# Hand-synchronised Bass kernel for group norm, sign, depthwise 3x3 binary convolution and residual add, using banded FP8 matmuls over a three-slot image pipeline

A Trainium2 kernel in raw Bass, reviewed for correctness before it was run.

## The reference

~~~python
import numpy as np
import jax
import jax.numpy as jnp
def _softmax(x, axis=-1):
    return jax.nn.softmax(x, axis=axis)
def _gelu(x):
    return jax.nn.gelu(x, approximate=True)
def _silu(x):
    return jax.nn.silu(x)
def _sigmoid(x):
    return jax.nn.sigmoid(x)
def _layernorm(x, axis=-1, eps=1e-5):
    m = jnp.mean(x, axis=axis, keepdims=True)
    v = jnp.var(x, axis=axis, keepdims=True)
    return (x - m) / jnp.sqrt(v + eps)
def _scatter_add(tgt, idx, src, axis=0):
    return tgt.at[idx].add(src)
def _segment_sum(src, seg, n):
    return jax.ops.segment_sum(src, seg, n)
kernel_name = 'mk_conv_preact_d1_conv_nhwc256_5f45c2'
def setup_inputs(seed: int = 0):
    np.random.seed(seed)
    _w = jnp.asarray
    def _rec_inputs():
        import jax
        import jax.numpy as jnp
        _gk = jax.random.key(seed)
        x = -8.268e-05 + 0.9999 * jax.random.normal(jax.random.fold_in(_gk, 1), (16, 112, 112, 256), jnp.float32)
        return x
    x = _rec_inputs()
    def _L0_conv_setup():
        import jax, jax.numpy as jnp
        import numpy as np
        @jax.custom_vjp
        def ste_sign(x):
            return jnp.where(x >= 0, jnp.ones((), x.dtype), -jnp.ones((), x.dtype))
        def _ste_fwd(x):
            return (ste_sign(x), x)
        def _ste_bwd(x, g):
            return (g * (jnp.abs(x) <= 1).astype(g.dtype),)
        ste_sign.defvjp(_ste_fwd, _ste_bwd)
        key = jax.random.key(seed)
        k1, k2 = jax.random.split(key)
        x = jax.random.normal(k1, (16, 112, 112, 256), dtype=jnp.float32)
        kernel = jax.random.normal(k2, (3, 3, 256, 1), dtype=jnp.float32) * 0.1
        return {'x': x, 'kernel': kernel}
    _L0_conv_all = _L0_conv_setup()
    _L0_conv_in = {k: v for k, v in _L0_conv_all.items() if k in ('kernel', )}
    del _L0_conv_all
    return {
        "x": x,
        "L0_conv_kernel": _L0_conv_in["kernel"],
    }
def reference(x, L0_conv_kernel):
    import jax
    import jax.numpy as jnp
    def _L0_conv_ref(x, kernel):
        import jax, jax.numpy as jnp
        import numpy as np
        @jax.custom_vjp
        def ste_sign(x):
            return jnp.where(x >= 0, jnp.ones((), x.dtype), -jnp.ones((), x.dtype))
        def _ste_fwd(x):
            return (ste_sign(x), x)
        def _ste_bwd(x, g):
            return (g * (jnp.abs(x) <= 1).astype(g.dtype),)
        ste_sign.defvjp(_ste_fwd, _ste_bwd)
        xq = ste_sign(x)
        kq = ste_sign(kernel)
        kh, kw, C, mult = kernel.shape
        rhs = kq.reshape(kh, kw, 1, C * mult)
        out = jax.lax.conv_general_dilated(xq, rhs, window_strides=(1, 1), padding='SAME', feature_group_count=C, dimension_numbers=('NHWC', 'HWIO', 'NHWC'))
        return out
    def _gn(v, G=32, eps=1e-5):
        B_, H_, W_, C_ = v.shape
        g = v.reshape(B_, H_, W_, G, C_ // G)
        m = jnp.mean(g, axis=(1, 2, 4), keepdims=True)
        s = jnp.var(g, axis=(1, 2, 4), keepdims=True)
        return ((g - m) / jnp.sqrt(s + eps)).reshape(v.shape)
    def _ln_c(v, eps=1e-6):
        m = jnp.mean(v, axis=-1, keepdims=True)
        s = jnp.var(v, axis=-1, keepdims=True)
        return (v - m) / jnp.sqrt(s + eps)
    def _ln_t(v, eps=1e-5):
        m = jnp.mean(v, axis=-1, keepdims=True)
        s = jnp.var(v, axis=-1, keepdims=True)
        return (v - m) / jnp.sqrt(s + eps)
    def _to_tokens(v):
        B_, H_, W_, C_ = v.shape
        return v.reshape(B_, H_ * W_, C_)
    def _from_tokens(t, like):
        return t.reshape(like.shape)
    x = x + _L0_conv_ref(_gn(x), L0_conv_kernel)
    return x
_drawn_inputs = setup_inputs
def setup_inputs(seed=0):
    import zlib
    import numpy as np
    out = dict(_drawn_inputs(seed))
    spreads = {}
    factors = {}
    for name, (base, spread) in spreads.items():
        noise = np.random.default_rng([zlib.crc32(name.encode()), seed]).standard_normal(out[name].shape)
        drawn = base * np.exp(spread * noise) if base else spread * noise
        out[name] = jnp.asarray(drawn.astype(out[name].dtype))
    for name, factor in factors.items():
        out[name] = (out[name] * factor).astype(out[name].dtype)
    return out
~~~

## The kernel

A first version; none has passed the check yet.

The kernel keeps image rows on 112 partitions and streams 32 units (one half of the channels of one image) through three SBUF slots. ScalarE sums each group, a small fp32 matmul turns the sums into means on every partition, and VectorE writes the sign of `x - mean` as ±0.5 in FP8. TensorE runs the depthwise convolution as 24 banded 112-row matmuls per group, with ±2 weights built from a periodic pattern and a band mask, and VectorE adds the result into the slot before it is stored. Means are issued a few groups ahead, and the next unit's first quad is issued from the tail of the current unit, so that the engines overlap across units.

~~~python
from contextlib import ExitStack
import concourse.bass as bass
from concourse import mybir
F32 = mybir.dt.float32
BF16 = mybir.dt.bfloat16
FP8 = mybir.dt.float8e4
U8 = mybir.dt.uint8
U32 = mybir.dt.uint32
ALU = mybir.AluOpType
ACT = mybir.ActivationFunctionType
IMAGES, H, W, C = 16, 112, 112, 256
TAPS = 3
GC = 8
HALVES = 2
HC = C // HALVES
GROUPS = HC // GC
UNITS = HALVES * IMAGES
SLOTS = 3
CHUNKS = 8
CW = W // CHUNKS
QUAD = 4
QUADS = GROUPS // QUAD
MEAN_LEAD = 3
LEAD = 2
SIGN_BUFS = 4
CONV_BUFS = 2
MATS = TAPS * GC
FULL = 128
GROUP_BYTES = MATS * H + FULL - H
PERIOD = 8
def conv_preact(nc: bass.Bass, x: bass.AP, kern: bass.AP, out: bass.AP):
    kern_rows = kern.rearrange("a b c m -> a (b c m)")
    TC = TAPS * C
    with ExitStack() as ctx:
        def sb(name, shape, dt):
            return ctx.enter_context(nc.sbuf_tensor(name, shape, dt))
        def sem(name):
            return ctx.enter_context(nc.semaphore(name))
        slots = sb("slots", [H, SLOTS, W, HC], F32)
        bands = sb("bands", [H, GROUPS * GROUP_BYTES], FP8)
        pattern = sb("pattern", [H, C // GC, MATS, PERIOD], FP8)
        signs = sb("signs", [H, SIGN_BUFS, W + 2, GC], FP8)
        sums = sb("sums", [H, SLOTS, GROUPS], F32)
        averager = sb("averager", [H, H], F32)
        in_band = sb("in_band", [H, H], F32)
        mask = sb("mask", [H, H], U8)
        conv = [ctx.enter_context(nc.psum_tensor(f"conv{i}", [FULL, GC, FULL], F32))
                for i in range(CONV_BUFS)]
        means = [ctx.enter_context(nc.psum_tensor(f"means{q}", [H, 512], F32))
                 for q in range(2)]
        unread = sb("unread", [H, 2, W, GC], U8)
        loaded = [sem(f"loaded{s}") for s in range(SLOTS)]
        stored = [[sem(f"stored{s}_{j}") for j in range(CHUNKS)] for s in range(SLOTS)]
        taps_cleared = sem("taps_cleared")
        taps_loaded = sem("taps_loaded")
        averager_ready = sem("averager_ready")
        borders_ready = sem("borders_ready")
        mask_step = sem("mask_step")
        pads_ready = sem("pads_ready")
        pattern_step = sem("pattern_step")
        bands_ready = sem("bands_ready")
        sums_ready = sem("sums_ready")
        means_ready = sem("means_ready")
        signs_ready = sem("signs_ready")
        conv_ready = sem("conv_ready")
        added = sem("added")
        taps = bands[:, 0:PERIOD * TC * 4].bitcast(F32).rearrange("p (x j) -> p x j", x=PERIOD)
        band_words = bands[:, :].bitcast(U32).rearrange("p (g n) -> p g n", g=GROUPS)
        pattern_words = pattern[:, :, :, :].rearrange("p g m b -> p g (m b)").bitcast(U32)
        mask_words = mask[:, :].bitcast(U32)
        PW = PERIOD // 4
        block = ctx.enter_context(nc.Block())
        def dram_chunk(t, u, j):
            half, image = u // IMAGES, u % IMAGES
            if isinstance(u, int):
                return t[image, :, j * CW:(j + 1) * CW, half * HC:(half + 1) * HC]
            return t[bass.ds(image, 1), :, j * CW:(j + 1) * CW,
                     bass.ds(half * HC, HC)].rearrange("a h w c -> (a h) w c")
        @block.sync
        def _(sp):
            def load(u, slot, j):
                sp.dma_start(slots[:, slot, j * CW:(j + 1) * CW, :],
                             dram_chunk(x, u, j)).then_inc(loaded[slot], 16)
            def store(u, slot, j):
                sp.dma_start(dram_chunk(out, u, j),
                             slots[:, slot, j * CW:(j + 1) * CW, :]).then_inc(stored[slot][j], 16)
            def turn(u, slot, round_, refill):
                sp.wait_ge(added, GROUPS * (u + 1))
                for j in range(CHUNKS + 2):
                    if j < CHUNKS:
                        store(u, slot, j)
                    if refill and j >= 2:
                        sp.wait_ge(stored[slot][j - 2], 16 * (round_ + 1))
                        load(u + SLOTS, slot, j - 2)
            for u in range(SLOTS):
                for j in range(CHUNKS):
                    load(u, u, j)
            refills = UNITS - SLOTS
            rounds = refills // SLOTS
            with sp.Fori(0, rounds) as r:
                for s in range(SLOTS):
                    turn(r * SLOTS + s, s, r, True)
            for u in range(rounds * SLOTS, UNITS):
                turn(u, u % SLOTS, u // SLOTS, u < refills)
            for s in range(SLOTS):
                for j in range(CHUNKS):
                    sp.wait_ge(stored[s][j], 16 * len(range(s, UNITS, SLOTS)))
        @block.gpsimd
        def _(pool):
            nc.gpsimd.memset(averager[:, :], 1.0 / (H * W * GC)).then_inc(averager_ready, 1)
            nc.gpsimd.memset(in_band[:, :], 255.0).then_inc(mask_step, 1)
            pool.wait_ge(mask_step, 1)
            nc.gpsimd.affine_select(out=in_band[:, :], in_=in_band[:, :], compare_op=ALU.is_ge,
                                    fill=0.0, base=1, pattern=[[1, H]],
                                    channel_multiplier=-1).then_inc(mask_step, 1)
            pool.wait_ge(mask_step, 2)
            nc.gpsimd.affine_select(out=in_band[:, :], in_=in_band[:, :], compare_op=ALU.is_ge,
                                    fill=0.0, base=1, pattern=[[-1, H]],
                                    channel_multiplier=1).then_inc(mask_step, 1)
            pool.wait_ge(mask_step, 3)
            nc.gpsimd.tensor_copy(mask[:, :], in_band[:, :]).then_inc(mask_step, 1)
            for b in range(SIGN_BUFS):
                nc.gpsimd.memset(signs[:, b, 0, :], 0.0)
                nc.gpsimd.memset(signs[:, b, W + 1, :], 0.0).then_inc(borders_ready, 1)
        @block.scalar
        def _(act):
            act.wait_ge(taps_cleared, 1)
            for r in range(PERIOD):
                for dh in range(TAPS):
                    place = (r + 1 - dh) % PERIOD
                    act.dma_start(taps[r:H:PERIOD, place, :],
                                  kern_rows[dh:dh + 1, :].to_broadcast([H // PERIOD, TC])
                                  ).then_inc(taps_loaded, 16)
            def unit_sums(u, slot, round_, after_first=True):
                act.wait_ge(loaded[slot], 16 * CHUNKS * (round_ + 1))
                for g in range(GROUPS):
                    if after_first or g >= 2:
                        act.wait_ge(sums_ready, u * GROUPS + g - 1)
                    nc.scalar.activation(unread[:, g % 2, :, :],
                                         slots[:, slot, :, g * GC:(g + 1) * GC], ACT.Copy,
                                         accum_out=sums[:, slot, g:g + 1]).then_inc(sums_ready, 1)
            for u in range(SLOTS):
                unit_sums(u, u, 0, after_first=u > 0)
            with act.Fori(1, UNITS // SLOTS) as r:
                for s in range(SLOTS):
                    unit_sums(r * SLOTS + s, s, r)
            for u in range(UNITS // SLOTS * SLOTS, UNITS):
                unit_sums(u, u % SLOTS, u // SLOTS)
        @block.tensor
        def _(pe):
            pe.wait_ge(averager_ready, 1)
            pe.wait_ge(borders_ready, SIGN_BUFS)
            pe.wait_ge(pads_ready, 1)
            def unit_means(u, slot, q):
                pe.wait_ge(sums_ready, u * GROUPS + QUAD * (q + 1))
                nc.tensor.matmul(means[q % 2][:, 0:QUAD], averager[:, :],
                                 sums[:, slot, q * QUAD:(q + 1) * QUAD],
                                 start=True, stop=True).then_inc(means_ready, 1)
            def unit(u, slot, after_first=True, last=False):
                half = u // IMAGES
                for g in range(GROUPS):
                    n = u * GROUPS + g
                    if g % QUAD == QUAD - MEAN_LEAD:
                        if g < GROUPS - MEAN_LEAD:
                            unit_means(u, slot, g // QUAD + 1)
                        elif not last:
                            unit_means(u + 1, (slot + 1) % SLOTS, 0)
                    pe.wait_ge(bands_ready, half * GROUPS + g + 1)
                    pe.wait_ge(signs_ready, n + 1)
                    if after_first or g >= CONV_BUFS:
                        pe.wait_ge(added, n + 1 - CONV_BUFS)
                    pe.nop(nofuse=True)
                    for c in range(GC):
                        for dw in range(TAPS):
                            at = g * GROUP_BYTES + (dw * GC + c) * H
                            last = nc.tensor.matmul(conv[g % CONV_BUFS][:, c, 0:W],
                                                    bands[:, at:at + FULL],
                                                    signs[:, g % SIGN_BUFS, dw:dw + W, c],
                                                    start=dw == 0, stop=dw == TAPS - 1)
                    last.then_inc(conv_ready, 1)
            unit_means(0, 0, 0)
            unit(0, 0, after_first=False)
            lead = (UNITS - 2) // SLOTS * SLOTS
            with pe.Fori(0, lead // SLOTS) as r:
                for s in range(SLOTS):
                    unit(r * SLOTS + s + 1, (s + 1) % SLOTS)
            for u in range(lead + 1, UNITS):
                unit(u, u % SLOTS, last=u == UNITS - 1)
        @block.vector
        def _(dve):
            nc.vector.memset(taps[:, :, :], 0.0).then_inc(taps_cleared, 1)
            dve.wait_ge(taps_loaded, 16 * PERIOD * TAPS)
            nc.vector.tensor_scalar(taps[:, :, :], taps[:, :, :], 0.0, 4.0,
                                    ALU.is_ge, ALU.mult).then_inc(pattern_step, 1)
            dve.wait_ge(pattern_step, 1)
            for dw in range(TAPS):
                nc.vector.tensor_scalar(
                    pattern[:, :, dw * GC:(dw + 1) * GC, :],
                    taps[:, :, dw * C:(dw + 1) * C].rearrange("p x (g c) -> p g c x", c=GC),
                    2.0, None, ALU.subtract, saturate=False).then_inc(pattern_step, 1)
            dve.wait_ge(pattern_step, 1 + TAPS)
            pads = band_words[:, :, MATS * H // 4:]
            nc.vector.memset(pads, 0).then_inc(pads_ready, 1)
            dve.wait_ge(mask_step, 4)
            def build(half, g):
                dst = band_words[:, g, 0:MATS * H // 4].rearrange("p (m a b) -> p m a b",
                                                                  m=MATS, b=PW)
                src = pattern_words[:, half * GROUPS + g, :].rearrange("p (m b) -> p m b", b=PW)
                src = src.unsqueeze(2).to_broadcast([H, MATS, H // PERIOD, PW])
                msk = mask_words.rearrange("p (a b) -> p a b", b=PW)
                msk = msk.unsqueeze(1).to_broadcast([H, MATS, H // PERIOD, PW])
                nc.vector.tensor_tensor(dst, msk, src, ALU.bitwise_and).then_inc(bands_ready, 1)
            def sign(u, slot, g):
                if g % QUAD == 0:
                    dve.wait_ge(means_ready, u * QUADS + g // QUAD + 1)
                    dve.nop(nofuse=True)
                nc.vector.tensor_scalar(signs[:, g % SIGN_BUFS, 1:W + 1, :],
                                        slots[:, slot, :, g * GC:(g + 1) * GC],
                                        means[g // QUAD % 2][:, g % QUAD:g % QUAD + 1], 0.5,
                                        ALU.is_ge, ALU.subtract,
                                        saturate=False).then_inc(signs_ready, 1)
            def add(u, slot, g):
                dve.wait_ge(conv_ready, u * GROUPS + g + 1)
                here = slots[:, slot, :, g * GC:(g + 1) * GC]
                nc.vector.tensor_tensor(here, here,
                                        conv[g % CONV_BUFS][0:H, :, 0:W].rearrange("p c w -> p w c"),
                                        ALU.add).then_inc(added, 1)
            def unit(u, slot, build_now=False, build_next=False, last=False):
                for g in range(GROUPS):
                    ahead = g + LEAD
                    if ahead < GROUPS:
                        if build_now:
                            build(0, ahead)
                        sign(u, slot, ahead)
                    elif not last:
                        sign(u + 1, (slot + 1) % SLOTS, ahead - GROUPS)
                    add(u, slot, g)
                    if build_next:
                        build(1, g)
            for g in range(LEAD):
                build(0, g)
                sign(0, 0, g)
            unit(0, 0, build_now=True)
            first = IMAGES - 1
            loops = (first - 1) // SLOTS
            with dve.Fori(0, loops) as r:
                for s in range(SLOTS):
                    unit(r * SLOTS + (s + 1), (s + 1) % SLOTS)
            for u in range(loops * SLOTS + 1, first + 1):
                unit(u, u % SLOTS, build_next=u == first)
            loops = (UNITS - 1 - IMAGES) // SLOTS
            with dve.Fori(0, loops) as r:
                for s in range(SLOTS):
                    unit(r * SLOTS + (IMAGES + s), (IMAGES + s) % SLOTS)
            for u in range(IMAGES + loops * SLOTS, UNITS):
                unit(u, u % SLOTS, last=u == UNITS - 1)
def kernel(x, L0_conv_kernel):
    import numpy as np
    import concourse.bacc as bacc
    from concourse.bass_utils import run_bass_kernel_spmd
    nc = bacc.Bacc("TRN2", target_bir_lowering=False, num_devices=1, dynamic_dma_scratch_size=1024)
    arrays = {"x_dram": np.ascontiguousarray(x), "kern_dram": np.ascontiguousarray(L0_conv_kernel)}
    ins = [nc.dram_tensor(n, a.shape, mybir.dt.from_np(a.dtype), kind="ExternalInput").ap()
           for n, a in arrays.items()]
    out = nc.dram_tensor("out_dram", x.shape, F32, kind="ExternalOutput").ap()
    conv_preact(nc, *ins, out)
    r = run_bass_kernel_spmd(nc, [arrays], core_ids=[0])
    return r.results[0]["out_dram"]
~~~

## The check

The check is the build for the chip, then a run in the instruction-level simulator with its race detector on. The run must end, and the outputs must be finite and agree with the reference within bounds. The ways it can end:

A. it passes
B. a data race: two accesses to the same memory (SBUF, PSUM or DRAM) that nothing orders, a PSUM bank conflict among them
C. a semaphore race: a wait that different increments can meet, or an increment or clear that is not ordered with a wait and can change what the wait sees
D. deadlock or hang: instructions wait on each other for ever, whether the build finds the cycle, the simulator stops, or the run times out
E. NaN or inf turns up in an output or on the way
F. wrong values: finite, but they differ from the reference by more than the check allows
G. a read of memory that was never written or still holds another tile's data, or an access out of bounds
H. the build refuses the kernel: no space, an operand or instruction that the hardware rules do not allow, or a check of the builder such as low-precision accumulation
I. the chip stops the program with an error

## The review, before the run

**Mean production against mean waits (highest risk).** VectorE's `sign` waits `means_ready >= u * QUADS + g // QUAD + 1` whenever `g % QUAD == 0`. TensorE must therefore produce four means per unit. Quads 1, 2 and 3 come from `unit_means(u, slot, g // QUAD + 1)` at g = 1, 5 and 9. Quad 0 of the next unit comes at g = 13, under `elif not last:`.

In TensorE's `unit`, `last` is a boolean parameter, but the inner loop rebinds it: `last = nc.tensor.matmul(...)`. The result is then used in `last.then_inc(conv_ready, 1)`. From the end of g = 0 the name holds an instruction object. At g = 13 `not last` is false unless that object defines falsy truth, which nothing suggests. So `unit_means(u + 1, (slot + 1) % SLOTS, 0)` is never emitted, in the straight-line calls or in the `Fori` body.

Counts for the first unit:
- `means_ready` reaches 4: the explicit `unit_means(0, 0, 0)` plus g = 1, 5, 9.
- VectorE at unit 0, g = 14 calls `sign(1, 1, 0)` and waits for 5. It has done 16 signs and 14 adds.
- TensorE finishes conv 14 and 15 (`added >= 13` and `>= 14` hold). It then enters unit 1, g = 0 and waits `signs_ready >= 17`, which is at 16. Its next mean, quad 1 of unit 1, sits behind that wait.
- SP waits `added >= 16`, which is at 14. ScalarE finishes the sums of units 1 and 2, then waits for the second load of slot 0.

No engine can move. VectorE's own `unit` also has a `last` parameter, but it never rebinds it.

**Means banks.** Quad q is written at g = 4q−3. By then TensorE has waited for sign 4q−4, so quad q−2 has been read. The other quad lies in the other bank. Safe.

**Conv PSUM.** `added >= n + 1 - CONV_BUFS` frees the buffer before reuse. Each buffer takes two banks, and six of eight banks are used in all. Four channels share a bank, but each channel's three taps finish before the next `start`. The PSUM page says `first_mm` clears bits and not data, so finished channels survive. Safe.

**Sign buffers.** `sign(n)` follows `add(n-3)`, which waited for conv n−3, so conv n−4 has finished with the slot. Border columns are zeroed and guarded by `borders_ready`. Safe.

**Bands and taps alias.** The taps take 24,576 of 43,264 bytes. Pads and builds wait on `pattern_step` 4. The last 128-column slice ends exactly at 23·112+128 = 2704, inside pads guarded by `pads_ready`. `build(1, g)` follows `add(15, g)`, after TensorE has read the old band. Safe.

**Sums and `unread`.** `sums_ready >= n - 1` covers the two-deep scratch. Reuse of a `sums` slot is ordered through add, store and load. Safe.

**DMA.** Each slot's `loaded` wait covers all eight chunks. Each chunk has its own `stored` semaphore before its refill. The 24 tap DMAs match the wait of 384. Safe.

**Band algebra.** Input row p feeds output p+1−dh, which matches `place`, and the mask keeps |p−j| ≤ 1. Weights of ±2 times signs of ±0.5 give ±1 exactly in FP8. Safe.

**Space.** SBUF totals 228,080 bytes per partition, against 229,376 less 1,024 of scratch. It is tight but fits.

**Numerics.** Only elements within fp32 rounding of the mean could flip sign, which should be a handful at most.

**Build acceptance.** The uint8 discard output with an fp32 `accum_out`, and the strided-partition tap DMA, look legal. Neither is proved by the code alone.

The place that deserves the least trust is the hand-off of quad 0 to the next unit in TensorE's `unit`.

A 2%, B 2%, C 1%, D 90%, E 0.5%, F 1%, G 0.5%, H 3%, I 0%.

Forecast: D.

## The result

The version deadlocked.

~~~text
DeadlockException: Deadlock detected!
simulate(): machine quiescent with 5 timeline(s) still parked — deadlock:
  core 0 I-1422: parked on SemWait { wait: SyncWait { sync_type: semaphore, id: 137, ant_name: Some("signs_ready"), wait_mode: sem_ge_reg, wait_value: None, wait_reg: Some("PE_tmp_1418") }, receive_overhead_ns: 12 }
  core 0 I-3528: parked on SemWait { wait: SyncWait { sync_type: semaphore, id: 136, ant_name: Some("means_ready"), wait_mode: sem_ge_imm, wait_value: Some(5), wait_reg: None }, receive_overhead_ns: 11 }
  core 0 I-4423: parked on SemWait { wait: SyncWait { sync_type: semaphore, id: 96, ant_name: Some("barrier_Pool_Activation_PE_DVE_SP_gather"), wait_mode: sem_ge_imm, wait_value: Some(4), wait_reg: None }, receive_overhead_ns: 8 }
  core 0 I-4426: parked on SemWait { wait: SyncWait { sync_type: semaphore, id: 139, ant_name: Some("added"), wait_mode: sem_ge_reg, wait_value: None, wait_reg: Some("SP_tmp_85") }, receive_overhead_ns: 0 }
  core 0 I-4477: parked on SemWait { wait: SyncWait { sync_type: semaphore, id: 100, ant_name: Some("loaded0"), wait_mode: sem_ge_reg, wait_value: None, wait_reg: Some("Activation_tmp_670") }, receive_overhead_ns: 4 }
  Core 0: PE waits for DVE, DVE waits for PE.
  The program has branches, so an instruction said to be still to come may never run.
  Core 0: PE is stuck at I-1422 (RegisterAlu, just before kernel.py:176): signs_ready (Sem137) is 16 and must be >= 17. DVE I-3529 (TensorScalarPtr, kernel.py:217) would add 1, but comes 1 instruction after I-3528, where DVE is stuck; 159 more instructions would add to it.
  Core 0: DVE is stuck at I-3528 (EventSemaphore, just before kernel.py:217): means_ready (Sem136) is 4 and must be >= 5. PE I-1452 (Matmult, kernel.py:156) would add 1, but comes 27 instructions after I-1422, where PE is stuck; 11 more instructions would add to it.
  Core 0: ACT is stuck at I-4477 (FusedRegOps, just before kernel.py:139): loaded0 (Sem100) is 128 and must be >= 256. SP I-130 (DMACopy, kernel.py:82) would add 16, but comes 9 instructions after I-4426, where SP is stuck; 15 more instructions would add to it.
  Core 0: PL is stuck at I-4423 (EventSemaphore, just after kernel.py:124): barrier_Pool_Activation_PE_DVE_SP_gather (Sem96) is 0 and must be >= 4. SP I-4420 (Drain) would add 1, but comes 173 instructions after I-4426, where SP is stuck; 3 more instructions would add to it.
[cut]
~~~

## The repair

A later version passed the same check. Against the failing version:

~~~diff
--- before.py
+++ after.py
@@ -173,11 +173,11 @@
                     for c in range(GC):
                         for dw in range(TAPS):
                             at = g * GROUP_BYTES + (dw * GC + c) * H
-                            last = nc.tensor.matmul(conv[g % CONV_BUFS][:, c, 0:W],
-                                                    bands[:, at:at + FULL],
-                                                    signs[:, g % SIGN_BUFS, dw:dw + W, c],
-                                                    start=dw == 0, stop=dw == TAPS - 1)
-                    last.then_inc(conv_ready, 1)
+                            product = nc.tensor.matmul(conv[g % CONV_BUFS][:, c, 0:W],
+                                                       bands[:, at:at + FULL],
+                                                       signs[:, g % SIGN_BUFS, dw:dw + W, c],
+                                                       start=dw == 0, stop=dw == TAPS - 1)
+                    product.then_inc(conv_ready, 1)
             unit_means(0, 0, 0)
             unit(0, 0, after_first=False)
             lead = (UNITS - 2) // SLOTS * SLOTS
~~~

## Why

**The fault.** TensorE's `def unit(u, slot, after_first=True, last=False)` uses the name `last` for two things. As a parameter it guards the hand-off to the next unit: `elif not last:` followed by `unit_means(u + 1, (slot + 1) % SLOTS, 0)`. Inside the tap loop, `last = nc.tensor.matmul(...)` rebinds it, so that `last.then_inc(conv_ready, 1)` can mark the final matmul. Only g = 13 consults the guard, and by then thirteen groups have rebound the name. An instruction object counts as true, so the hand-off mean is never emitted.

**Code order.** On TensorE, the missing mean belongs in unit 0 at g = 13, before conv 13. The next `means_ready` increment that exists is quad 1 of unit 1, at g = 1. It stands behind unit 1's g = 0, which waits `signs_ready` ≥ 17 and then issues 24 matmuls. On VectorE, unit 0 at g = 14 calls `sign(1, 1, 0)`, whose first step is the wait for `means_ready` ≥ 5. The 17th sign follows that wait.

**The meeting.**
- Unit 0 yields four means: the explicit `unit_means(0, 0, 0)` and those at g = 1, 5 and 9.
- VectorE has issued 16 signs and stops: "means_ready (Sem136) is 4 and must be >= 5".
- TensorE finishes unit 0, enters unit 1 and stops: "signs_ready (Sem137) is 16 and must be >= 17".
- Each waits for the other.

**The other three parked engines follow from this.** By the code, VectorE has done 14 adds, while SP's first turn needs 16. The printed text gives no value for `added`. ScalarE wants unit 3's data in slot 0, and 256 = 16·8·2 is not reached because SP does not refill. Pool waits at the closing barrier.

**The tool's remaining counts confirm the omission.** For `means_ready` it names one matmul and "11 more", so 12. The `Fori` body holds three units and unit 31 follows; at three means each that is 9 + 3 = 12. With the hand-off present the body would hold 12, and the total would be 15. The same way of counting, each loop body once, gives 2 + 48 + 48 + 48 + 14 = 160 remaining signs, which matches one named plus "159 more".

**The repair.** It renames the matmul variable to `product` in the assignment and in `product.then_inc(conv_ready, 1)`. The continuation lines only shift to keep their alignment. The parameter then keeps its value, and each unit but the final one emits the hand-off `unit_means(u + 1, (slot + 1) % SLOTS, 0)` at g = 13. In unit 0 this raises `means_ready` to 5 before VectorE needs it. No wait or count was loosened, so this cures the fault and does not merely silence the check. The diff has no unrelated lines, and the repaired version passed.

**Not settled.** The failing run stopped in the first hand-off, so by itself it says nothing about later units, the numerics or the second channel half. The pass of the repaired version covers those only as far as the check does.

## On a chip

It would hang on a chip too, because the missing increment is absent from the program itself and the two waits can never be met. The Trainium skill's page "Debugging Trainium Hangs" lists an unsatisfiable set of semaphore waits among the causes of kernel hangs. No chip run is shown.

## The review in hindsight

The review was right in cause and letter. The deciding step was to compare the four means per unit that VectorE waits for with what TensorE emits, and then to follow the guard of the fourth: "From the end of g = 0 the name holds an instruction object." It carried the counts to the exact stopping point, `means_ready` 4 against 5 and `signs_ready` 16 against 17, and the tool printed those values. It also predicted that SP and ScalarE would be held up behind the pair.

One step rested on an assumption: that the instruction object counts as true ("unless that object defines falsy truth, which nothing suggests"). The code shown could not close that point. The tool's count of 12 remaining `means_ready` increments does. No real flaw is visible. The areas it called safe agree with the pass of the repaired version, which changed nothing else.

## What to carry to other kernels

When Python code generates the instruction streams, check that no parameter used as a guard is rebound inside the loop that tests it. A reused name can drop an instruction from the build without any message. For each semaphore, count the increments emitted per unit against the waits per unit, above all at the hand-off from one unit to the next. In a deadlock report, the number of increments still to come can be compared with a hand count of the code to show whether an increment is late or was never emitted.
